# A change to a kernel

A Trainium2 kernel in Tile for eight cores. Each change is traced through the code before it is run; then its result is given, and at the end why.

## The inputs

From the reference program:

~~~python
kernel_name = 'mk_perceiver_d1_seqx_r4_c0166e'
~~~

The reference program's inputs, by name, type and shape, before any split over the cores:

~~~text
x: bfloat16 [8, 64, 256]
ctx_768: bfloat16 [8, 1601, 192]
L0_xattn_Wq: bfloat16 [256, 1024]
L0_xattn_Wk: bfloat16 [192, 1024]
L0_xattn_Wv: bfloat16 [192, 1024]
L0_xattn_Wo: bfloat16 [1024, 256]
L0_xattn_bo: bfloat16 [256]
L0_attn_norm_w: bfloat16 [256]
L0_attn_x_proj_w: bfloat16 [144, 256]
L0_attn_dt_proj_w: bfloat16 [256, 16]
L0_attn_dt_proj_b: bfloat16 [256]
L0_attn_A_log: bfloat16 [256, 64]
L0_attn_D: bfloat16 [256]
L0_attn_out_proj_w: bfloat16 [256, 256]
L0_ffn_weight: bfloat16 [256, 256]
L0_ffn_bias: bfloat16 [256]
~~~

## The kernel

This version passes the check below.

~~~python
import math
from concourse import mybir
BF = mybir.dt.bfloat16
F = mybir.dt.float32
I32 = mybir.dt.int32
ACT = mybir.ActivationFunctionType
OP = mybir.AluOpType
AX = mybir.AxisListType
KT = 13
LAST = 1601 - 12 * 128
nq = 32
PLAN = {"start": "ABA", "un": "CW", "pu": "B", "uta": "C", "pot": "ABA", "ot": "CB", "p1": "CABw", "sq": "C",
        "pv": "W", "f": "AA", "xrd": "BC", "pdt": "BCW", "az": "ABW", "dt": "l", "puu": "W", "u": "raCbc"}
PW = 416
C0 = 16
def input_shard_spec():
    b = ("core_a", "core_b", "hbm")
    return {"x": (b, None, None), "ctx_768": (b, None, None)}
def kernel(tc, ins, outs):
    nc = tc.nc
    V, S, G, T = nc.vector, nc.scalar, nc.gpsimd, nc.tensor
    out = outs[0]
    sb_cm = tc.sbuf_pool(name="sb", bufs=1)
    sb = sb_cm.__enter__()
    ps_cm = tc.psum_pool(name="ps", bufs=1)
    ps = ps_cm.__enter__()
    tiles = {}
    def tl(shape, dt, name):
        if name not in tiles:
            tiles[name] = sb.tile(shape, dt, name=name)
        return tiles[name]
    def pt(shape, dt, name, tag="gen", bufs=3):
        return ps.tile(shape, dt, name=name, tag=tag, bufs=bufs)
    S.preload_act_table_set("natural_log_exp_and_others")
    x_in = tl([65, 256], BF, "x_in")
    ctx = tl([128, 6, PW], BF, "ctx")
    ctxl = tl([LAST, 200], BF, "ctxl")
    wq = tl([128, 2, 1024], BF, "wq")
    wk = tl([96, 2, 1024], BF, "wk")
    wv = tl([96, 2, 1024], BF, "wv")
    wo = tl([128, 8, 256], BF, "wo")
    nw = tl([128, 2], BF, "nw")
    xpd = tl([16, 256], BF, "xpd")
    xbc = tl([128, 256], BF, "xbc")
    dtw = tl([128, 2, 16], BF, "dtw")
    dtb = tl([128, 256], BF, "dtb")
    alog = tl([128, 2, 64], BF, "alog")
    dD = tl([128, 2], BF, "dD")
    opw = tl([128, 2, 256], BF, "opw")
    fw = tl([128, 2, 256], BF, "fw")
    fb = tl([1, 256], BF, "fb")
    idf = tl([128, 128], F, "idf")
    V.memset(idf[:], 0.0)
    G.affine_select(out=idf[:], in_=idf[:], compare_op=OP.not_equal, fill=1.0, base=0,
                    pattern=[[-1, 128]], channel_multiplier=1)
    idb = tl([128, 128], BF, "idb")
    G.tensor_copy(idb[:], idf[:])
    zeros = tl([128, 512], BF, "zeros")
    V.memset(zeros[:], 0.0)
    eps = tl([128, 3], F, "eps")
    V.memset(eps[:, 2:3], -math.log(7.5))
    V.memset(eps[:, 0:1], 1e-5)
    V.memset(eps[:, 1:2], 1e-11)
    V.memset(ctx[:, :, C0 - 1:C0], 1.0)
    V.memset(ctx[:, :, C0 + 384:C0 + 385], 1.0)
    V.memset(ctxl[:, 0:1], 1.0)
    ones1 = tl([1, 64], BF, "ones1")
    V.memset(ones1[:], 1.0)
    onec = tl([128, 1], F, "onec")
    V.memset(onec[:], 1.0)
    V.memset(dtb[:], 0.0)
    ones = tl([128, nq], BF, "ones")
    V.memset(ones[:], 1.0)
    idx = tl([65, 64], BF, "idx")
    V.memset(idx[64:65], 1.0)
    G.tensor_copy(idx[0:64], idf[0:64, 0:64])
    meanb = tl([128, 128], BF, "meanb")
    V.memset(meanb[:], 1.0 / 256)
    def row(nm):
        return ins[nm][:].rearrange("(o d) -> o d", o=1)
    cx = ins["ctx_768"]
    main = cx[0, 0:1536, :].rearrange("(p t) c -> p (t c)", p=128)
    D = nc.sync.dma_start
    D(out=x_in[0:64], in_=ins["x"][0, :, :])
    D(out=wk[:], in_=ins["L0_xattn_Wk"][:, :].rearrange("(k p) f -> p k f", p=96))
    D(out=wq[:], in_=ins["L0_xattn_Wq"][:, :].rearrange("(k p) f -> p k f", p=128))
    for i in range(2):
        D(out=ctx[:, 3 * i:3 * i + 3, C0:C0 + 384],
          in_=main[:, 1152 * i:1152 * i + 1152].rearrange("p (t c) -> p t c", c=384))
    D(out=ctxl[:, 1:193], in_=cx[0, 1536:1601, :])
    D(out=xpd[:], in_=ins["L0_attn_x_proj_w"][0:16, :])
    D(out=xbc[:], in_=ins["L0_attn_x_proj_w"][16:144, :])
    D(out=dtw[:], in_=ins["L0_attn_dt_proj_w"][:, :].rearrange("(k p) r -> p k r", p=128))
    D(out=opw[:], in_=ins["L0_attn_out_proj_w"][:, :].rearrange("(k p) d -> p k d", p=128))
    with nc.allow_non_contiguous_dma(reason="small vectors"):
        D(out=nw[:], in_=ins["L0_attn_norm_w"][:].rearrange("(k p) -> p k", p=128))
        D(out=dD[:], in_=ins["L0_attn_D"][:].rearrange("(k p) -> p k", p=128))
    D(out=wv[:], in_=ins["L0_xattn_Wv"][:, :].rearrange("(k p) f -> p k f", p=96))
    D(out=wo[:], in_=ins["L0_xattn_Wo"][:, :].rearrange("(k p) d -> p k d", p=128))
    D(out=x_in[64:65], in_=row("L0_xattn_bo"))
    D(out=dtb[0:1], in_=row("L0_attn_dt_proj_b"))
    D(out=alog[:], in_=ins["L0_attn_A_log"][:, :].rearrange("(k p) n -> p k n", p=128))
    D(out=fw[:], in_=ins["L0_ffn_weight"][:, :].rearrange("(k p) d -> p k d", p=128))
    D(out=fb[:], in_=row("L0_ffn_bias"))
    def ctx_rows(kt, n, aug):
        if kt == 12:
            return ctxl[0:n, 0:193] if aug else ctxl[0:n, 1:193]
        o = C0 + 192 * (kt % 2)
        if not aug:
            return ctx[0:n, kt // 2, o:o + 192]
        return ctx[0:n, kt // 2, o - 1:o + 192] if kt % 2 == 0 else ctx[0:n, kt // 2, o:o + 193]
    def rows_of(kt):
        return 128 if kt < 12 else LAST
    order = tc.manual_schedule(engines={mybir.EngineType.PE})
    order.__enter__()
    st1 = tl([64, 6], F, "st1")
    V.bn_stats(st1[:], x_in[0:64])
    mv1 = tl([64, 2], F, "mv1")
    V.bn_aggr(mv1[:], st1[:])
    rs1 = tl([64, 1], F, "rs1")
    S.activation(rs1[:], mv1[:, 1:2], ACT.Ln, bias=eps[0:64, 0:1])
    S.activation(rs1[:], rs1[:], ACT.Exp, scale=-0.5)
    xn1 = tl([64, 256], BF, "xn1")
    V.tensor_scalar(xn1[:], x_in[0:64], mv1[:, 0:1], rs1[:], op0=OP.subtract, op1=OP.mult)
    warm = pt([128, 512], F, "warm")
    for _ in range(6):
        T.matmul(warm[:], lhsT=zeros[:, 0:128], rhs=zeros[:], start=True, stop=True)
    px = pt([128, 2, 64], BF, "px")
    for k in range(2):
        T.transpose(px[:, k, :], xn1[:, k * 128:(k + 1) * 128], idb[0:64, 0:64])
    xn1T = tl([128, 2, 64], BF, "xn1T")
    V.tensor_copy(xn1T[:], px[:])
    wkT = tl([128, 8, 192], BF, "wkT")
    for g in range(2):
        pw = pt([128, 4, 192], BF, "pw")
        for i in range(4):
            hp = 4 * g + i
            for k in range(2):
                T.transpose(pw[:, i, k * 96:(k + 1) * 96], wk[:, k, hp * 128:(hp + 1) * 128], idb[0:96, 0:96])
        (S.copy if g else V.tensor_copy)(wkT[:, 4 * g:4 * g + 4, :], pw[:])
    qT = tl([128, 8, 64], BF, "qT")
    for g in range(2):
        pq = pt([128, 4, 64], F, "pq")
        for i in range(4):
            hp = 4 * g + i
            for k in range(2):
                T.matmul(pq[:, i, :], lhsT=wq[:, k, hp * 128:(hp + 1) * 128], rhs=xn1T[:, k, :],
                         start=(i == 0 and k == 0), stop=(k == 1), skip_group_check=True)
        (V.tensor_copy if g else S.copy)(qT[:, 4 * g:4 * g + 4], pq[:])
    ctxT = tl([96, 2, KT * 128], BF, "ctxT")
    def ctx_transpose(k0, k1):
        pc = pt([96, 2, 4, 128], BF, "pc")
        for kt in range(k0, k1):
            n = rows_of(kt)
            for k in range(2):
                T.transpose(pc[:, k, kt - k0, 0:n], ctx_rows(kt, n, False)[:, k * 96:(k + 1) * 96], idb[0:n, 0:n])
        for k in range(2):
            for lo, hi, w in ((k0, min(k1, 12), 128), (max(k0, 12), k1, LAST)):
                if lo < hi:
                    src = pc[:, k, lo - k0:hi - k0, 0:w]
                    dst = ctxT[:, k, lo * 128:lo * 128 + (hi - lo) * w].rearrange("p (a b) -> p a b", b=w)
                    V.tensor_copy(dst, src)
    ctx_transpose(0, 4)
    qt = [tl([96, 2, 2, 8, nq], BF, "qt%d" % i) for i in range(2)]
    later = []
    for k in range(2):
        for h2 in range(2):
            pqt = pt([96, 8, 64], F, "pqt", tag="u", bufs=2) if k else pt([96, 8, 64], F, "pqt")
            r = slice(h2 * 64, h2 * 64 + 64)
            for hp in range(8):
                T.matmul(pqt[:, hp, :], lhsT=wkT[r, hp, k * 96:(k + 1) * 96], rhs=qT[r, hp, :],
                         start=(hp == 0), stop=True, skip_group_check=True)
            (V.tensor_copy if h2 else S.copy)(qt[0][:, k, h2], pqt[:, :, 0:nq])
            later.append((qt[1][:, k, h2], pqt[:, :, nq:2 * nq]))
    def prep_scan_weights():
        nwf = tl([128, 2], F, "nwf")
        G.tensor_copy(nwf[:], nw[:])
        xbcT = tl([128, 2, 192], BF, "xbcT")
        pp = pt([128, 2, 128], BF, "pp")
        for k in range(2):
            T.transpose(pp[:, k, :], xbc[:, k * 128:(k + 1) * 128], idb[:])
        for k in range(2):
            V.tensor_scalar(xbcT[:, k, 0:128], pp[:, k, :], nwf[:, k:k + 1], None, op0=OP.mult)
            G.tensor_copy(xbcT[:, k, 128:192], xbcT[:, k, 64:128])
        yield
        dtwT = tl([16, 256], BF, "dtwT")
        pd = pt([16, 2, 128], BF, "pd")
        for k in range(2):
            T.transpose(pd[:, k, :], dtw[:, k, :], idb[:])
        V.tensor_copy(dtwT[:], pd[:].rearrange("p k d -> p (k d)"))
        yield
        yield
        opwT = tl([128, 2, 256], BF, "opwT")
        po = pt([128, 2, 256], BF, "po")
        for k in range(2):
            for o in range(2):
                T.transpose(po[:, k, o * 128:(o + 1) * 128], opw[:, o, k * 128:(k + 1) * 128], idb[:])
        dDf = tl([128, 2], F, "dDf")
        G.tensor_copy(dDf[:], dD[:])
        for k in range(2):
            V.tensor_scalar(opwT[:, k, :], po[:, k, :], dDf[:, k:k + 1], None, op0=OP.mult)
        opwp = tl([128, 2, 2, 128], BF, "opwp")
        for o in range(2):
            for h in range(2):
                for f in range(2):
                    src = opw[:, o, f * 128:f * 128 + 128].rearrange("p (r h w j) -> p h w r j", r=4, h=2, w=2)[:, h]
                    G.tensor_copy(opwp[:, o, h, f * 64:f * 64 + 64].rearrange("p (w r j) -> p w r j", w=2, r=4), src)
        yield
        yield
        wdl = tl([128, 2, 256], BF, "wdl")
        pl = pt([128, 2, 256], F, "pl")
        for k in range(2):
            T.matmul(pl[:, k, :], lhsT=xpd[:, k * 128:(k + 1) * 128], rhs=dtwT[:], start=True, stop=True,
                     skip_group_check=True)
        for k in range(2):
            V.tensor_scalar(wdl[:, k, :], pl[:, k, :], nwf[:, k:k + 1], None, op0=OP.mult)
        yield
        yield
        opwS = tl([128, 2, 256], BF, "opwS")
        pn = pt([128, 2, 256], BF, "pn")
        for k in range(2):
            for o in range(2):
                T.transpose(pn[:, k, o * 128:(o + 1) * 128], opwp[:, o, k, :], idb[:])
        V.tensor_copy(opwS[:], pn[:])
        sel = tl([128, 2, 2, 4, 8], BF, "sel")
        for c in range(2):
            G.tensor_copy(sel[:, :, c], idf[:].rearrange("p (g x h t) -> p x h g t", x=2, h=2, t=8)[:, 0])
        expA = tl([128, 2, 64], BF, "expA")
        S.activation(expA[:], alog[:], ACT.Exp)
        m16 = tl([128, 16], BF, "m16")
        m8 = tl([128, 8], BF, "m8")
        mrh = tl([128, 8], BF, "mrh")
        mg = tl([128, 8], F, "mg")
        with nc.allow_low_precision(reason="zeros and ones"):
            V.tensor_reduce(m16[:], idf[:].rearrange("p (g j) -> p j g", g=8), axis=AX.X, op=OP.add)
            V.tensor_reduce(m8[:], idf[:].rearrange("p (g j) -> p j g", g=16), axis=AX.X, op=OP.add)
            V.tensor_reduce(mrh[:], idf[:].rearrange("p (g j) -> p g j", g=8), axis=AX.X, op=OP.add)
        V.tensor_reduce(mg[:], idf[:].rearrange("p (h g j) -> p g h j", h=2, g=8), axis=AX.XY, op=OP.add)
        mk1 = tl([128, 16, 34], BF, "mk1")
        mk2 = tl([128, 8, 32], BF, "mk2")
        G.tensor_copy(mk1[:], m16[:].unsqueeze(2).to_broadcast([128, 16, 34]))
        G.tensor_copy(mk2[:], m8[:].unsqueeze(2).to_broadcast([128, 8, 32]))
        expAm = tl([128, 2, 8, 64], BF, "expAm")
        for f in range(2):
            G.tensor_tensor(expAm[:, f], expA[:, f].unsqueeze(1).to_broadcast([128, 8, 64]),
                            mrh[:].unsqueeze(2).to_broadcast([128, 8, 64]), op=OP.mult)
        for i in range(2):
            G.memset(tl([128, 4, 128], BF, "lb%d" % i)[:], 0.0)
            G.memset(tl([128, 4, 153], BF, "cbd%d" % i)[:], 0.0)
            G.memset(tl([128, 128], BF, "u%d" % i)[:], 0.0)
            G.memset(tl([128, 2, 2, 64], BF, "uT%d" % i)[:], 0.0)
            G.memset(tl([128, 2, 2, 64], BF, "xrD%d" % i)[:], 0.0)
            G.memset(tl([128, 2, 34], BF, "dtr%d" % i)[:], 1e36)
    def quantize(src, p, nb, dst, tag):
        am = tl([p, nb], F, "am" + tag)
        V.tensor_reduce(am[:], src, axis=AX.X, op=OP.max, apply_absolute_value=True)
        sc = tl([p, nb], F, "sc" + tag)
        V.tensor_scalar(sc[:], am[:], 1.0 / 7.5, 1e-30, op0=OP.mult, op1=OP.max)
        rc = tl([p, nb], F, "rc" + tag)
        V.reciprocal(rc[:], sc[:])
        v = tl([p, nb, 32], F, "v" + tag)
        V.tensor_tensor(v[:], src, rc[:].unsqueeze(2).to_broadcast([p, nb, 32]), op=OP.mult)
        to_grid(v, p, nb, sc, dst, tag)
    def to_grid(v, p, nb, sc, dst, tag):
        m = tl([p, nb, 32], F, "m" + tag)
        V.tensor_scalar(m[:].bitcast(I32), v[:].bitcast(I32), 0x7F800000, None, op0=OP.bitwise_and)
        V.tensor_scalar(m[:], m[:], 1.0, 1.5 * 2.0 ** 20, op0=OP.max, op1=OP.mult)
        V.scalar_tensor_tensor(v[:], v[:], -(2.0 ** -20), m[:], op0=OP.add, op1=OP.add)
        V.tensor_tensor(v[:], v[:], m[:], op=OP.subtract)
        V.tensor_tensor(dst, v[:], sc[:].unsqueeze(2).to_broadcast([p, nb, 32]), op=OP.mult)
    def prep_centred():
        woc = tl([128, 8, 256], BF, "woc")
        wom = tl([128, 8], F, "wom")
        for g in range(4):
            w = slice(2 * g, 2 * g + 2)
            V.tensor_reduce(wom[:, w], wo[:, w, :], axis=AX.X, op=OP.add)
            V.tensor_scalar(wom[:, w], wom[:, w], 1.0 / 256, None, op0=OP.mult)
            G.tensor_tensor(woc[:, w, :], wo[:, w, :], wom[:, w].unsqueeze(2).to_broadcast([128, 2, 256]),
                            op=OP.subtract)
        xc = tl([65, 2, 256], BF, "xc")
        xcf = tl([65, 256], F, "xcf")
        xm = tl([65, 1], F, "xm")
        V.tensor_reduce(xm[:], x_in[:], axis=AX.X, op=OP.add)
        V.scalar_tensor_tensor(xcf[:], xm[:].to_broadcast([65, 256]), -1.0 / 256, x_in[:], op0=OP.mult, op1=OP.add)
        G.tensor_copy(xc[:, 0], xcf[:])
        G.tensor_tensor(xc[:, 1], xcf[:], xc[:, 0], op=OP.subtract)
    def prep_ffn_weights():
        wd = tl([128, 2, 256], BF, "wd")
        quantize(fw[:].rearrange("p k (b e) -> p (k b) e", e=32), 128, 16,
                 wd[:].rearrange("p k (b e) -> p (k b) e", e=32), "w")
        prep_centred()
        for _ in range(9):
            yield
        wdT = tl([128, 2, 256], BF, "wdT")
        po = pt([128, 2, 256], BF, "po")
        for k in range(2):
            for o in range(2):
                T.transpose(po[:, k, o * 128:(o + 1) * 128], wd[:, o, k * 128:(k + 1) * 128], idb[:])
        V.tensor_copy(wdT[:], po[:])
    den = tl([128, 8], F, "den")
    def run(work):
        for _ in work:
            pass
    def new_u():
        return [pt([128, 2, 256], F, "U", tag="u", bufs=2) for _ in range(2)]
    def ucol(kt):
        return slice(1, 194) if kt % 2 else slice(0, 193)
    def attend(i, work=None, first=0, drain=True):
        U = new_u()
        p, work = {}, work or iter(())
        drop = 0 if drain else 1
        def scores(kt):
            n = rows_of(kt)
            if i == 0 and kt == 0:
                for dst, src in later:
                    V.tensor_copy(dst, src)
            if i == 0 and kt in (2, 4, 7):
                ctx_transpose(*{2: (4, 6), 4: (6, 10), 7: (10, 13)}[kt])
            s = pt([128, 512], F, "s", tag="s", bufs=3)
            for k in range(2):
                T.matmul(s[0:n, :], lhsT=ctxT[:, k, kt * 128:kt * 128 + n],
                         rhs=qt[i][:, k].rearrange("p a b q -> p (a b q)"), start=(k == 0), stop=(k == 1))
            p[kt] = sb.tile([128, 512], BF, name="p", bufs=4)
            S.activation(p[kt][0:n, :], s[0:n, :], ACT.Exp, scale=0.125)
        for kt in range(-2, KT):
            if kt + 2 < KT:
                scores(kt + 2)
            if kt < 0:
                continue
            if first <= kt < KT - drop:
                next(work, None)
            n = rows_of(kt)
            for j in range(4):
                T.matmul(U[j // 2][:, j % 2, ucol(kt)], lhsT=p[kt][0:n, j * 128:(j + 1) * 128],
                         rhs=ctx_rows(kt, n, True), start=(kt == 0 and j % 2 == 0), stop=(kt == KT - 1),
                         skip_group_check=True)
            if first <= kt < KT - drop:
                next(work, None)
        if drain:
            run(work)
        return U
    def attend_max(i):
        U = new_u()
        for j in range(4):
            qcols = qt[i][:].rearrange("p k a b q -> p k (a b q)")
            mx = tl([128, 4], F, "rowmax")
            sp = []
            for b in range(4):
                w = min(512, 1601 - 512 * b)
                s = pt([128, 512], F, "smax", tag="gen" if b < 3 else "s", bufs=3)
                for k in range(2):
                    T.matmul(s[:, 0:w], lhsT=qcols[:, k, j * 128:(j + 1) * 128],
                             rhs=ctxT[:, k, 512 * b:512 * b + w], start=(k == 0), stop=(k == 1))
                V.tensor_reduce(mx[:, b:b + 1], s[:, 0:w], axis=AX.X, op=OP.max)
                sp.append(s)
            nm = tl([128, 1], F, "nm")
            V.tensor_reduce(nm[:], mx[:], axis=AX.X, op=OP.max)
            V.tensor_scalar(nm[:], nm[:], -0.125, None, op0=OP.mult)
            pr = tl([128, 1601], BF, "pr")
            for b in range(4):
                w = min(512, 1601 - 512 * b)
                S.activation(pr[:, 512 * b:512 * b + w], sp[b][:, 0:w], ACT.Exp, bias=nm[:], scale=0.125)
            for kt in range(KT):
                n = rows_of(kt)
                pp = pt([128, 128], BF, "pp", tag="s", bufs=3)
                T.transpose(pp[0:n, :], pr[:, kt * 128:kt * 128 + n], idb[:])
                p = tl([128, 128], BF, "pT%d" % (kt % 2))
                V.tensor_copy(p[0:n, :], pp[0:n, :])
                T.matmul(U[j // 2][:, j % 2, ucol(kt)], lhsT=p[0:n, :], rhs=ctx_rows(kt, n, True),
                         start=(kt == 0 and j % 2 == 0), stop=(kt == KT - 1), skip_group_check=True)
        return U
    x1T = tl([128, 2, 2, 2, 64], BF, "x1T")
    lnT = tl([128, 2, 2, 64], BF, "lnT")
    yx = tl([128, 2, 2, 64], BF, "yx")
    mean = tl([128, 128], F, "mean")
    V.memset(mean[:], 1.0 / 256)
    def finish_attention(i, U):
        rows = slice(i * nq, (i + 1) * nq)
        rden = tl([128, 4], F, "rden%d" % i)
        un = [tl([128, 2, 192], BF, "un%d%d" % (i, b)) for b in range(2)]
        for b in range(2):
            dd = den[:, i * 4 + 2 * b:i * 4 + 2 * b + 2]
            V.tensor_reduce(dd, U[b][:, :, 0:194:193], axis=AX.X, op=OP.add)
            V.reciprocal(rden[:, 2 * b:2 * b + 2], dd)
        for jj in range(2):
            V.tensor_scalar(un[0][:, jj, :], U[0][:, jj, 1:193], rden[:, jj:jj + 1], None, op0=OP.mult)
            S.activation(un[1][:, jj, :], U[1][:, jj, 1:193], ACT.Copy, scale=rden[:, 2 + jj:3 + jj])
        yield
        yield "un"
        uT = tl([96, 2, 16, nq], BF, "uTa%d" % i)
        pu = [pt([96, 4, 128], BF, "pu") for _ in range(2)]
        for k in range(2):
            for j in range(4):
                T.transpose(pu[k][:, j, :], un[j // 2][:, j % 2, k * 96:(k + 1) * 96], idb[:])
        yield "pu"
        for k in range(2):
            V.tensor_copy(uT[:, k].rearrange("p h q -> p (h q)"),
                                                   pu[k][:].rearrange("p a b -> p (a b)"))
        yield "uta"
        yield
        yield
        poT = pt([128, 8, nq], F, "poT")
        for k in range(2):
            for hp in range(8):
                for h2 in range(2):
                    h = 2 * hp + h2
                    T.matmul(poT[h2 * 64:h2 * 64 + 64, hp, :], lhsT=wv[:, k, h * 64:(h + 1) * 64],
                             rhs=uT[:, k, h2 * 8 + hp, :], start=(k == 0 and hp == 0), stop=(k == 1),
                             skip_group_check=True)
        oT = tl([128, 8, nq], BF, "oT%d" % i)
        (S.copy if i else V.tensor_copy)(oT[:], poT[:])
        yield "pot"
        yield
        yield
        woc, xc = tiles["woc"], tiles["xc"]
        pc = pt([128, 2, nq], F, "pc")
        for k in range(2):
            for j in range(2):
                T.matmul(pc[:, k, :], lhsT=xc[:, j, k * 128:k * 128 + 128], rhs=idx[:, rows],
                         start=(k + j == 0), stop=False, skip_group_check=True)
        yield "ot"
        for k in range(2):
            for hp in range(8):
                T.matmul(pc[:, k, :], lhsT=woc[:, hp, k * 128:k * 128 + 128], rhs=oT[:, hp, :],
                         start=False, stop=(hp == 7), skip_group_check=True)
        tiles["p1"] = pc, oT
    def rows_out(i, oT):
        rows = slice(i * nq, (i + 1) * nq)
        n = str(i)
        p1 = pt([128, 2, nq], F, "p1")
        for k in range(2):
            T.matmul(p1[:, k, :], lhsT=x_in[:, k * 128:k * 128 + 128], rhs=idx[:, rows],
                     start=(k == 0), stop=False, skip_group_check=True)
        for k in range(2):
            for hp in range(8):
                T.matmul(p1[:, k, :], lhsT=wo[:, hp, k * 128:k * 128 + 128], rhs=oT[:, hp, :],
                         start=False, stop=(hp == 7), skip_group_check=True)
        xs = tl([128, 2, nq], F, "xs" + n)
        S.copy(xs[:], p1[:])
        G.tensor_copy(x1T[:, 0, :, :, rows], xs[:].unsqueeze(2).to_broadcast([128, 2, 2, nq]))
        G.tensor_tensor(x1T[:, 1, :, :, rows], xs[:].unsqueeze(2).to_broadcast([128, 2, 2, nq]),
                        x1T[:, 0, :, :, rows], op=OP.subtract)
    def scan_front(i, p1):
        rows = slice(i * nq, (i + 1) * nq)
        n = str(i)
        pc, oT = p1
        sq = tl([128, 2, nq], BF, "sq" + n)
        S.activation(sq[:], pc[:], ACT.Square)
        c = tl([128, 2, nq], F, "cen" + n)
        S.copy(c[:], pc[:])
        yield "p1"
        yield
        if i == 0:
            rows_out(i, oT)
        yield "sq"
        pv = pt([128, nq], F, "pv")
        for k in range(2):
            T.matmul(pv[:], lhsT=meanb[:], rhs=sq[:, k], start=(k == 0), stop=(k == 1))
        yield "pv"
        f2 = tl([128, nq], F, "f2" + n)
        S.activation(f2[:], pv[:], ACT.Ln, bias=eps[:, 1:2], scale=1.0 + 1e-6)
        S.activation(f2[:], f2[:], ACT.Exp, scale=-0.5)
        f1 = tl([128, nq], F, "f1" + n)
        S.activation(f1[:], pv[:], ACT.Ln, bias=eps[:, 0:1])
        S.activation(f1[:], f1[:], ACT.Exp, scale=-0.5)
        yield
        yield "f"
        xrD = tiles["xrD" + n]
        xrT = xrD[:, :, 0, 0:nq]
        V.tensor_tensor(xrD[:, :, :, 0:nq], c[:].unsqueeze(2).to_broadcast([128, 2, 2, nq]),
                        f2[:].unsqueeze(1).unsqueeze(1).to_broadcast([128, 2, 2, nq]), op=OP.mult)
        xw = tl([128, 2, nq], BF, "xw" + n)
        G.tensor_tensor(xw[:], xrT, nw[:].unsqueeze(2).to_broadcast([128, 2, nq]), op=OP.mult)
        lt = tl([128, 2, nq], BF, "lt" + n)
        G.tensor_tensor(lt[:], c[:], f1[:].unsqueeze(1).to_broadcast([128, 2, nq]), op=OP.mult)
        G.tensor_copy(lnT[:, :, :, rows], lt[:].unsqueeze(2).to_broadcast([128, 2, 2, nq]))
        wdl, xbcT = tiles["wdl"], tiles["xbcT"]
        yield "xrd"
        yield
        yield
        pdt = pt([128, 2, nq], F, "pdt")
        for kk in range(2):
            T.matmul(pdt[:, kk, :], lhsT=dtb[:, kk * 128:(kk + 1) * 128], rhs=ones[:],
                     start=(kk == 0), stop=False, skip_group_check=True)
        for kk in range(2):
            for k in range(2):
                T.matmul(pdt[:, kk, :], lhsT=wdl[:, k, kk * 128:(kk + 1) * 128], rhs=xrT[:, k, :],
                         start=False, stop=(k == 1), skip_group_check=True)
        pbc = pt([128, 128], F, "pbc")
        for k in range(2):
            T.matmul(pbc[:, 0:64], lhsT=xrD[:, k].rearrange("p h t -> p (h t)"), rhs=xbcT[:, k, 0:64],
                     start=(k == 0), stop=(k == 1), skip_group_check=True)
        for k in range(2):
            T.matmul(pbc[:, 64:64 + nq], lhsT=xbcT[:, k, 64:192], rhs=xrT[:, k, :],
                     start=False, stop=(k == 1), skip_group_check=True)
        yield "pdt"
        az = tl([128, 2, nq], F, "az" + n)
        S.activation(az[:], pdt[:], ACT.Abs)
        S.activation(az[:], az[:], ACT.Exp, scale=-1.0)
        S.activation(az[:], az[:], ACT.Ln, bias=1.0)
        yield
        yield "az"
        dt = tl([128, 2, nq], BF, "dt" + n)
        V.scalar_tensor_tensor(dt[:], pdt[:], 0.0, az[:], op0=OP.max, op1=OP.add)
        uT = tiles["uT" + n]
        V.tensor_tensor(uT[:, :, :, 0:nq], dt[:].unsqueeze(2).to_broadcast([128, 2, 2, nq]),
                        xw[:].unsqueeze(2).to_broadcast([128, 2, 2, nq]), op=OP.mult)
        dtr = tiles["dtr" + n]
        o = 1 - i
        V.tensor_copy(dtr[:, :, 1:nq + 1 - o], dt[:, :, o:])
        yield "dt"
        lb, cbd, mg = tiles["lb" + n], tiles["cbd" + n], tiles["mg"]
        bs = tl([128, 64], BF, "bs" + n)
        S.copy(bs[:], pbc[:, 0:64])
        for h in range(2):
            r = slice(h * 64, h * 64 + nq)
            G.tensor_tensor(lb[r, :, h * 64:h * 64 + 64], bs[r].unsqueeze(1).to_broadcast([nq, 4, 64]),
                            mg[r, 0:4].unsqueeze(2).to_broadcast([nq, 4, 64]), op=OP.mult)
        for h in range(2):
            r = slice(h * 64, h * 64 + 64)
            S.copy(cbd[r].rearrange("p g (a b) -> p g a b", b=17)[:, :, 0:8, h * 8],
                   pbc[r, 64:64 + nq].rearrange("p (g t) -> p g t", g=4))
        yield "ut"
        yield
        yield
        pu = pt([128, 2, 128], BF, "puu")
        for h in range(2):
            T.transpose(pu[:, h, :], uT[:, h].rearrange("p h t -> p (h t)"), idb[:])
        yield "puu"
        u = tiles["u" + n]
        for h in range(2):
            r = slice(h * 64, h * 64 + nq)
            (S.copy if h else V.tensor_copy)(
                u[r].rearrange("p (g j) -> p g j", j=16),
                pu[r].rearrange("p f (r h j) -> p (f r) h j", h=2, j=16)[:, :, h, :])
        yield "u"
        yield
        if i:
            rows_out(i, oT)
    def scan(i):
        n = str(i)
        seg = nq + i
        mk1, mk2, expAm = tiles["mk1"], tiles["mk2"], tiles["expAm"]
        dtr, u, lb, cbd = tiles["dtr" + n], tiles["u" + n], tiles["lb" + n], tiles["cbd" + n]
        rows = slice(i * nq, (i + 1) * nq)
        H = tl([128, 128, seg], BF, "H" + n)
        got = []
        def outputs(lo, hi, t0=0, t1=8):
            if not got:
                got.append(pt([128, 128], F, "yR"))
            yR = got[0]
            for t in range(t0, t1):
                for g in range(4):
                    T.matmul(yR[g * 32:g * 32 + 32, lo:hi], lhsT=cbd[:, g, t * 16:t * 16 + 32],
                             rhs=H[:, lo:hi, g * 8 + t + i], start=(t == 0 and lo == 0), stop=(t == 7),
                             skip_group_check=True, tile_position=(0, g * 32))
        b1, b2, es, pbs = {}, {}, {}, {}
        def left(q):
            f, w = q // 2, q % 2
            E = V if q == 0 else G
            if True:
                bd1 = sb.tile([128, 8, 34], BF, name="bd1", bufs=3)
                E.tensor_tensor(bd1[:, :, 0:seg], mk1[:, w * 8:w * 8 + 8, 0:seg],
                                dtr[:, f, 0:seg].unsqueeze(1).to_broadcast([128, 8, seg]), op=OP.mult)
                b1[q] = bd1
        def right(q):
            f, w = q // 2, q % 2
            E = V if q == 0 else G
            if True:
                bd2 = sb.tile([128, 8, 4, 8], BF, name="bd2", bufs=3)
                uv = u[:, f * 64:f * 64 + 64].rearrange("p (r w j) -> p w r j", r=4, w=2)[:, w]
                E.tensor_tensor(bd2[:], mk2[:].rearrange("p t (r j) -> p t r j", r=4),
                                uv.unsqueeze(1).to_broadcast([128, 8, 4, 8]), op=OP.mult)
                b2[q] = bd2
        def decays(c):
            q, r = c // 4, c % 4
            f = q // 2
            if q not in b1:
                left(q)
            pa = pt([128, 8, seg], F, "pa", tag="gen" if tiles["inside"] else "s", bufs=3)
            T.matmul(pa[:], lhsT=expAm[:, f, 2 * r:2 * r + 2, :].rearrange("p h n -> p (h n)"),
                     rhs=b1[q][:, :, 0:seg], start=True, stop=True)
            if r == 2 and q < 3:
                left(q + 1)
                right(q + 1)
            es[c] = sb.tile([128, 8 * seg], BF, name="e", bufs=6)
            S.activation(es[c][:], pa[:].rearrange("p d t -> p (d t)"), ACT.Exp, scale=-1.0)
        def inputs(c):
            q, r = c // 4, c % 4
            d0 = c * 8
            if q not in b2:
                right(q)
            if tiles["inside"] or tiles["early"]:
                pb = pt([128, 8, seg], F, "pb")
            else:
                pb = pt([128, 8, seg], F, "pb", tag="u", bufs=2)
            if i:
                T.matmul(pb[:, :, 0], lhsT=idb[:], rhs=tiles["H0"][:, d0:d0 + 8, nq - 1],
                         start=True, stop=True, skip_group_check=True)
            for g in range(4):
                T.matmul(pb[:, :, i + g * 8:i + g * 8 + 8].rearrange("p d t -> p t d"), lhsT=lb[:, g, :],
                         rhs=b2[q][:, :, r, :], start=(g == 0 and not i), stop=True, skip_group_check=True)
            pbs[c] = pb
        def states(c):
            d0 = c * 8
            pb = pbs.pop(c)
            V.tensor_tensor_scan(H[:, d0:d0 + 8, :].rearrange("p d t -> p (d t)"), es[c][:],
                                 pb[:].rearrange("p d t -> p (d t)"), 0.0, op0=OP.mult, op1=OP.add)
        pos = {"A": 0, "B": 0, "C": 0}
        def do(what):
            c = pos[what]
            if c < 16:
                pos[what] += 1
                {"A": decays, "B": inputs, "C": states}[what](c)
            return c < 16
        tiles["ctl%d" % i] = do, pos, left, right
        if i and tiles["early"]:
            yield
        while pos["C"] < 16:
            if pos["A"] == pos["C"]:
                do("A")
            if tiles["inside"]:
                yield
            if pos["A"] <= pos["C"] + (not tiles["inside"]):
                do("A")
            c = pos["C"]
            if c < 16:
                if pos["B"] == c:
                    do("B")
                do("C")
                if i and c >= 12:
                    outputs(0, 96, 2 * c - 24, 2 * c - 22)
                yield
        if i == 0:
            tiles["done"] = True
            yield
            for t in range(0, 8, 2):
                outputs(0, 128, t, t + 2)
                yield
        else:
            outputs(96, 128)
            keep_warm(512)
        yS = tl([128, 128], BF, "yS")
        V.tensor_copy(yS[:], got[0][:])
        yield
        pyt = pt([128, 2, 2, nq], F, "pyt")
        T.matmul(pyt[:].rearrange("p h c t -> p (h c t)"), lhsT=yS[:],
                 rhs=tiles["sel"][:].rearrange("p h c g t -> p (h c g t)"), start=True, stop=True)
        if i:
            keep_warm(512)
            keep_warm(256)
        yield
        V.tensor_copy(yx[:, :, :, rows], pyt[:])
    mine = tl([64, 256], BF, "mine")
    px = []
    def finish_early():
        pp = pt([128, 384], F, "px2")
        px[:] = [pp[:, 0:256], pp[:, 256:384]]
        for k in range(2):
            for j in range(2):
                T.matmul(px[0][:, k * 128:k * 128 + 128], lhsT=x1T[:, j, k].rearrange("p c q -> p (c q)"), rhs=idb[:],
                         start=(k + j == 0), stop=False, skip_group_check=True)
        yield
        for k in range(2):
            for j in range(2):
                T.matmul(px[1][k * 64:k * 64 + 64, :], lhsT=x1T[:, j, k, 0, :], rhs=idb[:],
                         start=False, stop=False, skip_group_check=True)
        yield
        yield from terms(tiles["opwT"], lnT, False)
    def terms(w, lhs, stop):
        for k in range(2):
            T.matmul(px[0], lhsT=lhs[:, k].rearrange("p c q -> p (c q)"), rhs=w[:, k], start=False,
                     stop=(stop and k == 1), skip_group_check=True)
        yield
        for k in range(2):
            for c in range(2):
                T.matmul(px[1][c * 64:c * 64 + 64, :], lhsT=lhs[:, k, c, :], rhs=w[:, k, c * 128:(c + 1) * 128],
                         start=False, stop=(stop and k == 1), skip_group_check=True)
    def finish():
        run(terms(tiles["opwS"], yx, True))
        for _ in range(10):
            keep_warm(512)
        st = tl([128, 6], F, "st3")
        V.bn_stats(st[:], px[0])
        mv = tl([128, 2], F, "mv3")
        V.bn_aggr(mv[:], st[:])
        lv = tl([128, 1], F, "lv3")
        rs = tl([128, 2], F, "rs3")
        S.activation(lv[:], mv[:, 1:2], ACT.Ln, bias=eps[:, 0:1])
        S.activation(rs[:, 0:1], lv[:], ACT.Exp, scale=-0.5, bias=eps[:, 2:3])
        S.activation(rs[:, 1:2], lv[:], ACT.Exp, scale=-0.5)
        v = tl([128, 4, 32], F, "vx")
        V.tensor_scalar(v[:].rearrange("p b e -> p (b e)"), px[1], mv[:, 0:1], None, op0=OP.subtract)
        am = tl([128, 4], F, "amx")
        V.tensor_reduce(am[:], v[:], axis=AX.X, op=OP.max, apply_absolute_value=True)
        sc = tl([128, 4], F, "scx")
        V.tensor_scalar(sc[:], am[:], rs[:, 0:1], 1e-30, op0=OP.mult, op1=OP.max)
        rc = tl([128, 4], F, "rcx")
        V.reciprocal(rc[:], sc[:])
        V.scalar_tensor_tensor(v[:], v[:], rs[:, 1:2], rc[:].unsqueeze(2).to_broadcast([128, 4, 32]),
                               op0=OP.mult, op1=OP.mult)
        xd = tl([128, 4, 32], BF, "xd")
        to_grid(v, 128, 4, sc, xd[:], "x")
        pxd = pt([128, 2, 64], BF, "pxd")
        T.transpose(pxd[:].rearrange("p c q -> p (c q)"), xd[:].rearrange("p b e -> p (b e)"), idb[:])
        xdT = tl([128, 2, 64], BF, "xdT")
        V.tensor_copy(xdT[:], pxd[:])
        res = px[0][0:64, :]
        T.matmul(res, lhsT=ones1[:], rhs=fb[:], start=False, stop=False, skip_group_check=True)
        for k in range(2):
            T.matmul(res, lhsT=xdT[:, k, :], rhs=tiles["wdT"][:, k, :], start=False, stop=(k == 1),
                     skip_group_check=True)
        V.tensor_copy(mine[:], res)
    def after_attention(i, U):
        yield from finish_attention(i, U)
        yield from scan_front(i, tiles["p1"])
    def prep():
        yield from prep_scan_weights()
        yield from prep_ffn_weights()
    def paced(work):
        for step in work:
            if step is None:
                yield
    def both(*works):
        for w in works:
            yield from w
    U0 = attend(0, prep(), 2)
    tail = paced(after_attention(0, U0))
    next(tail)
    tiles["inside"], tiles["done"], tiles["early"] = True, False, False
    scan0 = both(tail, scan(0))
    U1 = attend(1, scan0, 1, False)
    tiles["inside"] = False
    order.__exit__(None, None, None)
    def guard():
        okd = tl([128, 8], F, "okd")
        V.tensor_scalar(okd[:], den[:], 1e-18, None, op0=OP.is_ge)
        V.scalar_tensor_tensor(okd[:], den[:], 1e18, okd[:], op0=OP.is_le, op1=OP.mult)
        okm = tl([128, 1], F, "okm")
        V.tensor_reduce(okm[:], okd[:], axis=AX.X, op=OP.min)
        yield
        pok = pt([1, 1], F, "pok")
        T.matmul(pok[:], lhsT=okm[:], rhs=onec[:], start=True, stop=True)
        yield
        oki = tl([1, 1], I32, "oki")
        V.tensor_copy(oki[:], pok[:])
    def keep_warm(n):
        if "idle" not in tiles:
            tiles["idle"] = pt([128, 512], F, "idle", tag="s", bufs=3)
        T.matmul(tiles["idle"][:, 0:n], lhsT=idb[:], rhs=zeros[:, 0:n], start=True, stop=True)
    def fill(plan):
        do0, do1 = tiles["ctl0"][0], tiles["ctl1"][0]
        for a in plan:
            if a in "wW":
                keep_warm(512 if a == "W" else 256)
            elif a == "l":
                tiles["ctl1"][2](0)
            elif a == "r":
                tiles["ctl1"][3](0)
            else:
                (do0 if a in "ABC" else do1)(a.upper())
    with tc.manual_schedule(engines={mybir.EngineType.PE, mybir.EngineType.DVE, mybir.EngineType.Activation,
                                     mybir.EngineType.Pool}):
        chain = after_attention(1, U1)
        tiles["early"] = True
        scan1 = scan(1)
        next(scan1)
        fill(PLAN["start"])
        for step in chain:
            if step == "un":
                tiles["early"] = False
            fill(PLAN.get(step, ""))
        while tiles["ctl0"][1]["C"] < 16:
            fill("ABCW")
        extra = both(scan0, finish_early(), guard())
        for k in range(1, 16):
            next(scan1)
            if next(extra, extra) is extra:
                keep_warm(256)
        run(extra)
        run(scan1)
    with tc.manual_schedule(engines={mybir.EngineType.PE}):
        finish()
    good = nc.values_load(tiles["oki"][0:1, 0:1], min_val=0, max_val=128)
    with tc.If(good < 128, preferred_fallthrough_block=False):
        for i in range(2):
            run(after_attention(i, attend_max(i)))
            run(scan(i))
        run(finish_early())
        finish()
    ps_cm.__exit__(None, None, None)
    every = tl([64, 8, 256], BF, "every")
    with tc.collective(replica_groups=[list(range(8))], shared_outs=[every[:]], sems=1) as cc:
        (recv,) = cc.sems
        cc.remote_dma_broadcast_einops(every[:], mine[:], remote_sem=recv, repeat="R p f -> S p R f")
        cc.wait_inc(recv, 16, acquire=[every[:]])
    nc.sync.dma_start(out=out[:, :, :].rearrange("b q d -> q b d"), in_=every[:])
    sb_cm.__exit__(None, None, None)
~~~

## The check

Each version is built for the chip and then run in the instruction-level simulator with its race detector on. The run must end, and the outputs must be finite and agree with the reference within bounds. A version can fail by a data race, a semaphore race, a deadlock, NaN or inf, wrong values, a read of memory that it has not written, or a refusal by the build. The simulator fills memory that was never written with NaN and refuses most reads of bytes that still belong to an earlier tile. Tile gives a tile its slot at its first write; tiles of one tag take their slots in the order in which the code first writes them, while other ready work may be reordered; a deadlock over slots is found when the kernel is built. The race detector takes semaphore waits and drains, with what follows from them, as order. Queue order serves between TensorE's matmuls and transposes, except in the row-tile case below; on another engine it does not order a compute instruction's write after an earlier compute instruction's read, whatever the distance. It also counts as data races, when nothing orders them, two engines on one PSUM bank and 32-partition quadrant, reads included; two matmuls from different row tiles of one tiling mode into one bank and quadrant; and two Pool instructions in which different Q7 cores both read or both write the same 16 partitions, the cores being counted from each operand's start partition. A wait on an engine's compute instruction covers its earlier compute instructions. Most reads of SBUF or PSUM bytes last written under another tensor's name are refused, padding included.

## Change 1, to the kernel above

~~~diff
--- before.py
+++ after.py
@@ -271,17 +271,18 @@
     def prep_centred():
         woc = tl([128, 8, 256], BF, "woc")
         wom = tl([128, 8], F, "wom")
-        for g in range(4):
-            w = slice(2 * g, 2 * g + 2)
-            V.tensor_reduce(wom[:, w], wo[:, w, :], axis=AX.X, op=OP.add)
-            V.tensor_scalar(wom[:, w], wom[:, w], 1.0 / 256, None, op0=OP.mult)
-            G.tensor_tensor(woc[:, w, :], wo[:, w, :], wom[:, w].unsqueeze(2).to_broadcast([128, 2, 256]),
-                            op=OP.subtract)
+        junk = tl([128, 256], BF, "junk")
+        for g in range(8):
+            S.activation(junk[:], wo[:, g, :], ACT.Copy, scale=1.0 / 256, accum_out=wom[:, g:g + 1])
         xc = tl([65, 2, 256], BF, "xc")
         xcf = tl([65, 256], F, "xcf")
         xm = tl([65, 1], F, "xm")
-        V.tensor_reduce(xm[:], x_in[:], axis=AX.X, op=OP.add)
-        V.scalar_tensor_tensor(xcf[:], xm[:].to_broadcast([65, 256]), -1.0 / 256, x_in[:], op0=OP.mult, op1=OP.add)
+        S.activation(junk[0:65], x_in[:], ACT.Copy, scale=1.0 / 256, accum_out=xm[:])
+        for g in range(4):
+            w = slice(2 * g, 2 * g + 2)
+            G.tensor_tensor(woc[:, w, :], wo[:, w, :], wom[:, w].unsqueeze(2).to_broadcast([128, 2, 256]),
+                            op=OP.subtract)
+        G.tensor_tensor(xcf[:], x_in[:], xm[:].to_broadcast([65, 256]), op=OP.subtract)
         G.tensor_copy(xc[:, 0], xcf[:])
         G.tensor_tensor(xc[:, 1], xcf[:], xc[:, 0], op=OP.subtract)
     def prep_ffn_weights():
@@ -634,28 +635,29 @@
         if i == 0:
             tiles["done"] = True
             yield
-            for t in range(0, 8, 2):
-                outputs(0, 128, t, t + 2)
+            for t in range(0, 8, 4):
+                outputs(0, 128, t, t + 4)
+                yield
                 yield
         else:
             outputs(96, 128)
             keep_warm(512)
         yS = tl([128, 128], BF, "yS")
-        V.tensor_copy(yS[:], got[0][:])
-        yield
-        pyt = pt([128, 2, 2, nq], F, "pyt")
+        (V.tensor_copy if i else S.copy)(yS[:], got[0][:])
+        yield
+        pyt = pt([128, 2, 2, nq], F, "pyt", tag="u", bufs=2)
         T.matmul(pyt[:].rearrange("p h c t -> p (h c t)"), lhsT=yS[:],
                  rhs=tiles["sel"][:].rearrange("p h c g t -> p (h c g t)"), start=True, stop=True)
         if i:
             keep_warm(512)
             keep_warm(256)
         yield
-        V.tensor_copy(yx[:, :, :, rows], pyt[:])
+        (V.tensor_copy if i else S.copy)(yx[:, :, :, rows], pyt[:])
     mine = tl([64, 256], BF, "mine")
     px = []
     def finish_early():
-        pp = pt([128, 384], F, "px2")
-        px[:] = [pp[:, 0:256], pp[:, 256:384]]
+        p0, p1 = pt([128, 256], F, "px0"), pt([128, 128], F, "px1")
+        px[:] = [p0[:], p1[:]]
         for k in range(2):
             for j in range(2):
                 T.matmul(px[0][:, k * 128:k * 128 + 128], lhsT=x1T[:, j, k].rearrange("p c q -> p (c q)"), rhs=idb[:],
@@ -664,7 +666,7 @@
         for k in range(2):
             for j in range(2):
                 T.matmul(px[1][k * 64:k * 64 + 64, :], lhsT=x1T[:, j, k, 0, :], rhs=idb[:],
-                         start=False, stop=False, skip_group_check=True)
+                         start=(j == 0), stop=False, skip_group_check=True)
         yield
         yield from terms(tiles["opwT"], lnT, False)
     def terms(w, lhs, stop):
@@ -734,16 +736,17 @@
     order.__exit__(None, None, None)
     def guard():
         okd = tl([128, 8], F, "okd")
-        V.tensor_scalar(okd[:], den[:], 1e-18, None, op0=OP.is_ge)
-        V.scalar_tensor_tensor(okd[:], den[:], 1e18, okd[:], op0=OP.is_le, op1=OP.mult)
-        okm = tl([128, 1], F, "okm")
-        V.tensor_reduce(okm[:], okd[:], axis=AX.X, op=OP.min)
-        yield
-        pok = pt([1, 1], F, "pok")
-        T.matmul(pok[:], lhsT=okm[:], rhs=onec[:], start=True, stop=True)
+        oke = tl([128, 8], F, "oke")
+        G.tensor_scalar(okd[:], den[:], 1e-18, None, op0=OP.is_ge)
+        G.tensor_scalar(oke[:], den[:], 1e18, None, op0=OP.is_le)
+        G.tensor_tensor(okd[:], okd[:], oke[:], op=OP.mult)
+        yield
+        pok = pt([1, 1], F, "pok", tag="u", bufs=2)
+        for j in range(8):
+            T.matmul(pok[:], lhsT=okd[:, j:j + 1], rhs=onec[:], start=(j == 0), stop=(j == 7))
         yield
         oki = tl([1, 1], I32, "oki")
-        V.tensor_copy(oki[:], pok[:])
+        S.copy(oki[:], pok[:])
     def keep_warm(n):
         if "idle" not in tiles:
             tiles["idle"] = pt([128, 512], F, "idle", tag="s", bufs=3)
@@ -781,8 +784,8 @@
         run(scan1)
     with tc.manual_schedule(engines={mybir.EngineType.PE}):
         finish()
-    good = nc.values_load(tiles["oki"][0:1, 0:1], min_val=0, max_val=128)
-    with tc.If(good < 128, preferred_fallthrough_block=False):
+    good = nc.values_load(tiles["oki"][0:1, 0:1], min_val=0, max_val=1024)
+    with tc.If(good < 1024, preferred_fallthrough_block=False):
         for i in range(2):
             run(after_attention(i, attend_max(i)))
             run(scan(i))
~~~

### Trace

1. Hunks in order.
 - `prep_centred`: the row means of `wo` and `x_in` move from VectorE to eight plus one `S.activation(... ACT.Copy, scale=1.0 / 256, accum_out=...)`. A new bf16 SBUF tile `junk` (512 B a partition) takes the elementwise output. `xcf` is now a Pool subtraction.
 - `scan`, i == 0: outputs go four t per step instead of two. `yS` and `yx` are copied by ScalarE for i = 0. `pyt` moves from tag `gen` to tag `u`.
 - `finish_early`: `px2` (one bank, 384 columns) becomes `px0` (256) and `px1` (128), both tag `gen`, and the first write of `px[1]` gets `start=(j == 0)`.
 - `guard`: the comparisons move to Pool with a new `oke`. `okm` goes, eight fp32 matmuls sum into `pok` (tag `u`), and ScalarE writes `oki`.
 - The bound 128 becomes 1024 in `values_load` and `If`.

2. Means. Is the arithmetic kept? `wom[:, g:g + 1]` receives the sum over 256 columns of `wo[:, g, :]`/256, which is the mean. g runs 0..7, so all eight columns are written before `wom[:, w]`, w = 0:2 … 6:8, is read. `xm` is now the mean rather than the sum, and `xcf = x_in - xm` equals the old `-xm/256 + x_in`. The scale is a power of two, so a bf16 `junk` value loses nothing either. The Trainium skill's page on ScalarE activation tables says that the accumulator output adds the fp32 results along the free dimension. `wom` and `xm` are fp32, so no low-precision accumulation arises.

3. Operands of that hunk. `ACT.Copy` with a scale already appears in `finish_attention`, and Copy is filler in every table set, so no wrong set is read. `x_in` has 65 rows: 0..63 from `ins["x"]`, row 64 from `row("L0_xattn_bo")`. Both are DMAs into the same tile, so a read of `x_in[:]` depends on both. `junk` is only ever written; the repeated writes are by one engine and are tile accesses that Tile tracks. The Pool subtraction takes a bf16 tensor and an fp32 broadcast, all in SBUF and all starting at partition 0, so within this instruction no two Q7 cores share 16 partitions. Closed.

4. Step count of scan 0. Old: four (outputs, yield) pairs. New: two trips of outputs plus two yields, again four yields. t covers 0..3 then 4..7. `start=(t == 0 and lo == 0)` is met on trip one and `stop=(t == 7)` on trip two. The interleaving with `scan1` is unchanged.

5. Can `pyt` in tag `u` meet `U1`, which holds both `u` slots during `attend(1, scan0, 1, False)`? That call makes 2 × 11 = 22 `next` calls (kt 1..11). After `next(tail)`, `paced` has 12 bare yields left: two after "uta", two after "pot", one each after "p1" and "pv", two after "xrd", one after "pdt", two after "ut", one after "u". Ten calls reach `scan(0)`, at two per chunk, so C reaches 5. `pyt` is not reached there. The plan adds eight C, and the `ABCW` loop brings C to 16, after `finish_attention` has read `U1`.

6. The tail, with k the loop index. `PLAN["u"]` did one `c`, so trip k runs chunk c = k of scan 1. `extra` does: k = 1 done; 2 outputs 0..3 (`yR0`, gen); 3 empty; 4 outputs 4..7; 5 empty; 6 `yS` on ScalarE; 7 `pyt`; 8 `yx`, then `px0`; 9 `px1`; 10 and 11 the terms and the Pool compares; 12 `pok`; 13 `oki` and keep warm; 14 and 15 keep warm.

7. Tag `gen`, three slots: is there a cycle? `yR0` is released by the copy at k = 6. `px0` comes at k = 8 and `px1` at k = 9, both held to the end of `finish`. `yR1` is first written at k = 12, when `c >= 12`: the third slot. Nothing else takes `gen` between: `inside` and `early` are False, so `pb` uses `u` and `pa` uses `s`; `idle` uses `s`; `rows_out` and `scan_front` are over. `pxd` in `finish` needs a slot, and `yR1` has been released by `V.tensor_copy(yS[:], got[0][:])` before it. Three suffices. With `pyt` or `pok` still in `gen` a fourth live tile would have been possible; the tag moves remove that.

8. Tag `u`, two slots. At k = 7, `pb7` is written and consumed by its scan, then `pyt` takes the other slot. At k = 8 `pb8` comes before the `yx` copy in program order, so, if it is to wait only on what comes earlier there, it must take `pb7`'s slot, which the C of chunk 7 releases earlier. At k = 12 `pok` follows `pb12`; at k = 13 `pb13` can take `pb12`'s slot, then `oki` releases `pok`. Every release wait points to an instruction earlier in the manual order, so no cycle forms. Scan 1's `pyt` comes after chunk 15 is consumed. Closed.

9. The PSUM bits of `px1`. `px[1][k*64:k*64+64, :]` with `start` at j = 0: k = 0 clears and writes quadrants 0 and 1, k = 1 quadrants 2 and 3. The Trainium skill's PSUM page gives the zero region as the bank times the quadrants written, so the second start leaves the first group's bits alone. j = 1 and the later `terms` accumulate with bits set. `px0`: the first matmul has M = 128 and clears the bank; columns 128:256 then find clear bits and overwrite. Without its own start `px1` would have depended on stale bits. All 128×128 elements are written before `finish` reads them.

10. ScalarE copies. `yS` is one tile for both scans; scan 0's reader is `pyt` at k = 7, and scan 1's VectorE write is later and tracked. `yx` gets columns 0..31 from ScalarE and 32..63 from VectorE. `pyt` fills all of its [128, 128] before the read. Bank sharing between ScalarE and TensorE is per tile and ordered by dependency.

11. Guard. `den` has eight columns written, i*4 + 2b + {0, 1}. It, `okd` and `oke` are SBUF, legal for Pool. Each matmul is `okd[:, j:j + 1]` against `onec`, K = 128, both fp32, one group with start at j = 0 and stop at j = 7. The sum is 128 × 8 = 1024 when all is good, exact in fp32 and int32, and `good < 1024` matches it. No other line reads `okm`. ScalarE may read PSUM and write `oki` in SBUF. Whether the Pool form of `tensor_scalar` with a comparison is accepted, the Trainium skill does not say; it is an elementwise SBUF op with immediates.

12. The `If` body. `attend_max` holds three `gen` tiles; after `finish` all of them are free. Its `U` pair is released by `finish_attention` before `scan` uses `u` for `pb` and `pyt`. `finish_early` takes two `gen` slots after both `yR` are done, and `pxd` the third. Closed.

13. Weighing. No fault was met. The riskiest new access is the second long-lived `gen` tile, `px1` beside `px0`, while `yR1` is written; the count of three closes it, because `pyt` and `pok` use `tag="u"`. A small residue remains in the builder's acceptance of the Pool compares and of `accum_out` with Copy. The forecast is a pass.

Verdict before the run: it passes the check (chance of passing: 86 in 100).

### Result

The version passed the check.

## Why change 1 passed

A near version read memory that it had not written, or went out of bounds:

~~~text
concourse.bass_interp.WorkerFailure: Worker process crashed during simulation: 1 (exit code 1), 2 (exit code 1), 3 (exit code 1), 4 (exit code 1), 5 (exit code 1), 6 (exit code 1), 7 (exit code 1), 8 (exit code 1)
Worker 1 raised RuntimeError: Attempt to read data for psum tensor px1_1348 (id: 124) accessed memory that's potentially conflicting with
- p1_1153 (line 33, id: 97)
(The other workers' errors are in this exception's `raised`, and on stderr.)
~~~

From that version to this one:

~~~diff
--- before.py
+++ after.py
@@ -667,5 +667,5 @@
             for j in range(2):
                 T.matmul(px[1][k * 64:k * 64 + 64, :], lhsT=x1T[:, j, k, 0, :], rhs=idb[:],
-                         start=(k + j == 0), stop=False, skip_group_check=True)
+                         start=(j == 0), stop=False, skip_group_check=True)
         yield
         yield from terms(tiles["opwT"], lnT, False)
~~~

The easiest place to break was `px[1]`, which this change moves out of `px2` into a bank of its own. In the kernel before, one `start=(k + j == 0)` on `px[0]` covered both halves, because `pp[:, 256:384]` lay in the same bank and found its bits cleared. In `px1` nothing else clears the bits.

`start=(j == 0)` makes k = 0 clear and overwrite partitions 0 to 63, and k = 1 partitions 64 to 127. The Trainium skill's PSUM page limits a clear to the bank and the 32-partition quadrants written, so the second start spares the first group.

The near version had `start=(k + j == 0)`. Its k = 1 matmuls, on partitions 64 to 127, ran without a start, so the first one met whatever bits an earlier tile of that slot had left, and where they were set it accumulated onto old data. The message names this: a read of `px1_1348` touched memory that conflicts with `p1_1153`, most likely the tile `pt([128, 2, nq], F, "p1")` of `rows_out`, also tag `gen`. The message does not name the instruction, but the first k = 1 matmul fills all 128 columns of partitions 64 to 127, so a later read would find bytes of `px1` itself: the reader is that matmul, accumulating. By the page's accumulate rule the same stale sum would arise on the chip; that was not run.

The trace in hindsight. Step 9 decided it: it gave the quadrant rule and said that without its own start `px1` "would have depended on stale bits", which the near version's run bears out.

Step 8 stands in "it must take `pb7`'s slot", under the condition put there: `U1` has left both slots, chunk 7's tile and `pyt` hold them, and of their two releases only that of chunk 7's tile comes before `pb8` in program order. Step 5's counts also stand: 22 calls, 12 bare yields, 10 left, C = 5. Step 6 holds for `px0`, at k = 8. Step 7 is right that three slots suffice, but wrong in two details. The last reader of `px1` is the `V.tensor_scalar` that fills `v`, before `pxd`, so only `px0` is held to the end of `finish`. And only `pok` in `gen` would have been a fourth live tile: `yR0` is released before scan 0's `pyt`, which is released before `px0`, and `yR1` is released before scan 1's `pyt`; step 13 repeats this about `pyt`. Step 4's "The interleaving with `scan1` is unchanged" holds from `yS` on; outputs 2 and 3, and 6 and 7, now come one trip earlier.

Step 11 left open whether Pool takes `tensor_scalar` with a comparison, and step 13 whether `accum_out` with Copy builds; the pass settles both for the build and simulator. The body of `If` may not have been executed.

To carry over. When a PSUM region that accumulates under another region's start moves to its own bank, check that in every 32-partition quadrant it writes, the first matmul carries a start.
